# A change to a kernel

A Trainium2 kernel in raw Bass. Each change is traced through the code before it is run; then its result is given, and at the end why.

## The inputs

The reference program's inputs, by name, type and shape:

~~~text
x: float32 [64, 128, 256]
ctx_1024: float32 [64, 128, 256]
g_xattn: float32 [2]
g_ffn: float32 [2]
L0_ffn_w1: float32 [1024, 256]
L0_ffn_conv_w: float32 [1024, 1, 3]
L0_ffn_conv_b: float32 [1024]
L0_ffn_w2: float32 [256, 1024]
L1_xattn_Wq: float32 [256, 256]
L1_xattn_Wk: float32 [256, 256]
L1_xattn_Wv: float32 [256, 256]
L1_ffn_gate_weight: float32 [8, 256]
L1_ffn_e_score_correction_bias: float32 [8]
L1_ffn_gate_proj: float32 [8, 128, 256]
L1_ffn_up_proj: float32 [8, 128, 256]
L1_ffn_down_proj: float32 [8, 256, 128]
~~~

## The kernel

This version passes the check below. Parts that the changes do not touch are left out, as marked.

~~~python
from contextlib import ExitStack
import concourse.bass as bass
from concourse import mybir
F32 = mybir.dt.float32
F16 = mybir.dt.float16
ALU = mybir.AluOpType
ACT = mybir.ActivationFunctionType
AX = mybir.AxisListType
P = 128
TILES = 64
D = 256
DC = D // P
HEADS = 16
DH = D // HEADS
SLOT = 4 * DH
VW = 2 * DH
HG = 4
NG = HEADS // HG
PAIRS = HEADS // 2
UNROLL = 8
HID = 1024
HC = HID // P
GT = 4
# ... lines 24 to 28 left out
WS = 32.0
XS = 64.0
LN_EPS = 1e-5
MAGIC = 12582912.0
def reach(engine, semaphore, value):
    if isinstance(value, int) and value <= 0:
        return
    engine.wait_ge(semaphore, value)
# ... lines 37 to 41 left out
            step(j * period + u, u)
    for i in range(count, count + tail):
        step(i, i % period)
def head_of(g, k):
    return 8 * (g // 2) + 2 * k + g % 2, g % 2
def inside(t, count):
# ... lines 48 to 78 stand in the diff
            pool.wait_ge(const_made, 1)
            nc.gpsimd.affine_select(out=m.ident32[:, :], in_=m.ident32[:, :], pattern=[[-1, P]], compare_op=ALU.is_equal,
                                    fill=0.0, base=0, channel_multiplier=1).then_inc(const_made, 1)
            pool.wait_ge(const_made, 2)
# ... lines 83 to 100 stand in the diff
            def _(sp):
# ... lines 102 to 126 stand in the diff
        hi = ctx.enter_context(nc.sbuf_tensor("proj_hi", [P, 3, DC, D], F16))
        lo = ctx.enter_context(nc.sbuf_tensor("proj_lo", [P, 3, DC, D], F16))
        loaded, hi_ok, lo_ok, turned, copied = (sem(f"proj_{n}") for n in ("loaded", "hi_ok", "lo_ok", "turned", "copied"))
        def start_loads(sp):
            for n, name in enumerate(("L1_xattn_Wq", "L1_xattn_Wk", "L1_xattn_Wv")):
                sp.dma_start(raw[:, n, :, :], io[name].rearrange("(c p) d -> p c d", p=P)).then_inc(loaded, 16)
        deviation_stage(nc, m, sem, "deviation", start_loads)
        block = ctx.enter_context(nc.Block())
        @block.vector
        def _(dve):
            dve.wait_ge(loaded, 48)
            dve.wait_ge(hi_ok, 1)
            nc.vector.scalar_tensor_tensor(out=lo[:], in0=raw[:], scalar=WS, in1=hi[:], op0=ALU.mult, op1=ALU.subtract).then_inc(lo_ok, 1)
            for n in range(4):
                dve.wait_ge(turned, n + 1)
                dst = (w_hi, w_lo)[n // 2][:, n % 2, :]
                nc.vector.tensor_copy(dst, psum[n % 2][:, 0:6 * P]).then_inc(copied, 1)
            dve.wait_ge(copied, 4)
        @block.scalar
        def _(act):
            act.wait_ge(loaded, 48)
            nc.scalar.activation(hi[:], raw[:], ACT.Copy, scale=WS).then_inc(hi_ok, 1)
        @block.gpsimd
        def _(pool):
            make_spread(pool)
        @block.tensor
        def _(pe):
            for n in range(4):
                pe.wait_ge((hi_ok, lo_ok)[n // 2], 1)
                reach(pe, copied, n - 1)
                src = (hi, lo)[n // 2]
                for k in range(6):
                    last = nc.tensor.transpose(psum[n % 2][:, k * P:(k + 1) * P],
                                               src[:, k // 2, k % 2, (n % 2) * P:(n % 2 + 1) * P], m.ident16[:, :])
                last.then_inc(turned, 1)
# ... lines 162 to 165 left out
        def _(sp):
            sp.nop()
def attention_stage(nc, io, m, layer, sem_scope):
    L = layer
    scale = WS if layer else 1.0
    TL, SL, EL, VL = (n + L for n in (1, 2, 3, 4))
    FL, last_lag = VL + 1, VL + 2
    head = UNROLL * (-(-last_lag // UNROLL))
    with ExitStack() as ctx:
        held = []
        ctx.callback(recycle, nc, held)
        def sem(name):
            held.append(nc.alloc_semaphore(f"a{layer}_{name}"))
            return held[-1]
        def sb(name, shape, dt):
            return ctx.enter_context(nc.sbuf_tensor(f"a{layer}_{name}", shape, dt))
        def bank(name, dt=F32):
            return ctx.enter_context(nc.psum_tensor(f"a{layer}_{name}", [P, 2048 // (4 if dt == F32 else 2)], dt))
        def banks(name):
            return ctx.enter_context(nc.psum_tensor(f"a{layer}_{name}", [P, 2 * HG * P], F32))
        if layer:
            turn = q_bank = k_bank = bank("turn", F16)
        else:
            q_bank, k_bank = bank("turn0", F16), bank("turn1", F16)
# ... lines 190 to 192 left out
        def make_spread(pool):
            nc.gpsimd.memset(spread[:], scale * scale).then_inc(spread_made, 1)
            pool.wait_ge(spread_made, 1)
            nc.gpsimd.affine_select(out=spread[:], in_=spread[:], pattern=[[-1, PAIRS], [0, P]],
                                    compare_op=ALU.is_equal, fill=0.0, base=0, channel_multiplier=1).then_inc(spread_made, 1)
            pool.wait_ge(spread_made, 2)
            nc.gpsimd.affine_select(out=spread[:], in_=spread[:], pattern=[[-1, PAIRS], [0, P]],
                                    compare_op=ALU.not_equal, fill=scale * scale, base=-SLOT, channel_multiplier=1).then_inc(spread_made, 1)
            pool.wait_ge(spread_made, 3)
        if layer:
# ... lines 203 to 210 stand in the diff
        else:
            out_t = bank("out_t")
        KR, VR = 2, (4 if layer else UNROLL)
        q_stack = sb("q_stack", [P, 2, HEADS, 4, DH], F16)
        k_stack = sb("k_stack", [P, KR, HEADS, 4, DH], F16)
        q_turned = sb("q_turned", [P, 4, HEADS // 2, P], F16)
        k_turned = sb("k_turned", [P, 4, HEADS // 2, P], F16)
        normed = sb("normed", [P, 2, D], F32)
        v_pad = sb("v_pad", [P, VR, HEADS, VW], F32)
        exp32 = sb("exp32", [P, 2, NG, HG * P], F32)
        out_t_sb = sb("out_t_sb", [P, NG, P], F32)
        maxes = sb("maxes", [P, HEADS], F32)
        neg_max = sb("neg_max", [P, 2, 2, SLOT], F16)
        neg_max_t = sb("neg_max_t", [P, 2, P], F16)
        rsum = sb("rsum", [P, HEADS], F32)
# ... lines 226 to 231 stand in the diff
        q_turn, k_turn, m_turn = sem("q_turn"), sem("k_turn"), sem("m_turn")
        q_copied, k_copied, m_copied = sem("q_copied"), sem("k_copied"), sem("m_copied")
        scores_ok, max_ok, neg_ok = sem("scores_ok"), sem("max_ok"), sem("neg_ok")
        scores_t_ok, exp_ok, v_ok = sem("scores_t_ok"), sem("exp_ok"), sem("v_ok")
        values_ok, evicted, out_ok, rsum_ok, out_read, fin_ok = (sem(n) for n in (
            "values_ok", "evicted", "out_ok", "rsum_ok", "out_read", "fin_ok"))
# ... lines 238 to 259 stand in the diff
                def _(sp):
                    sp.wait_ge(cl_ok, 3 * EXPERTS)
                    load_experts(nc, sp, io, m)
            heads = lambda ap: ap.rearrange("p (h d) -> p h d", h=HEADS)
            twice = lambda ap: ap.rearrange("p (h a d) -> p h a d", h=HEADS, a=1).broadcast_to([P, HEADS, 2, DH])
            block_of = lambda g: 2 * (g % 2) + g // 2
# ... lines 266 to 268 left out
            def _(pe):
# ... lines 270 to 273 left out
                def do_scores(t, u, p):
                    if p == 0:
                        reach(pe, q_copied, t + 1)
                        reach(pe, k_copied, t + 1)
                    reach(pe, max_ok, t * 2 + p)
                    for k in range(HG):
                        for half in range(2):
                            h, _ = head_of(2 * p + half, k)
                            r = SLOT * half
                            last = nc.tensor.matmul(score[:, column(half, k)], q_turned[r:r + SLOT, u % 4, h // 2, :],
                                                    k_turned[r:r + SLOT, u % 4, h // 2, :], start=True, stop=True)
                    last.then_inc(scores_ok, 1)
                def do_scores_t(t, u, p):
# ... lines 287 to 301 left out
                def do_values(t, u):
# ... lines 303 to 313 left out
                    last.then_inc(values_ok, 1)
                def turn_out(t):
                    reach(pe, evicted, t + 1)
                    if not layer:
                        reach(pe, out_read, t)
                    for n in range(NG):
                        last = nc.tensor.transpose(out[:, n * P:(n + 1) * P], out_t_sb[:, n, :], m.ident32[:, :])
                    last.then_inc(out_ok, 1)
                def turn_stack(dst, stack, signal):
                    for n in range(PAIRS):
# ... lines 324 to 329 stand in the diff
                        reach(pe, nl_ok, t + 1)
                        reach(pe, cl_ok, t + 1)
                        reach(pe, k_copied, t - 1)
                        for n in range(4 * DC):
                            last = nc.tensor.transpose(turn[:, n * P:(n + 1) * P],
                                                       split[:, u % 2, n // DC, (n % DC) * P:(n % DC + 1) * P], m.ident16[:, :])
                        last.then_inc(s_turn, 1)
                    def project(dst, first, cols, u, source, signal):
                        for n, (part, w) in enumerate(parts):
                            for c in range(DC):
                                last = nc.tensor.matmul(dst[:, 0:cols], split_t[:, u % 2, (part + source) * DC + c, :],
                                                        w[:, c, first:first + cols], start=(n == 0 and c == 0), stop=(n == 2 and c == DC - 1))
                        last.then_inc(signal, 1)
                def step(i, u):
# ... lines 344 to 361 stand in the diff
                            reach(pe, s_copied, i)
                        elif not layer:
                            reach(pe, q_copied, i - TL)
# ... lines 365 to 392 stand in the diff
            @block.vector
            def _(dve):
                def take_max(t, p):
# ... lines 396 to 401 stand in the diff
                    uT, uS, uE, uF = ((u - lag) % UNROLL for lag in (TL, SL, EL, FL))
                    if run_exps:
                        reach(dve, m_turn, i - (EL - 1))
                        nc.vector.tensor_copy(neg_max_t[:, uE % 2, :], neg_turned).then_inc(m_copied, 1)
                    if run_project:
                        reach(dve, s_turn, i)
                        reach(dve, kv_proj, i - 2)
                        nc.vector.tensor_copy(split_t[:, (u - 1) % 2, :, :], turn[:, :].rearrange("p (n k) -> p n k", k=P)).then_inc(s_copied, 1)
                    if run_scores:
                        reach(dve, neg_ok, i - SL)
                        take_max(i - SL, 0)
                    if run_turn:
# ... lines 414 to 457 stand in the diff
                        nc.vector.bn_stats(m.stats[:, t, :], m.x[:, t, :])
                run_steps(dve, step, UNROLL, head, TILES, last_lag)
            @block.scalar
            def _(act):
                nc.scalar.preload_act_table(ACT.Exp)
                def do_exp(t, u, p):
                    reach(act, scores_t_ok, t * 2 + (p + 1))
                    if p == 0:
                        reach(act, values_ok, t - 1)
                    nc.scalar.activation(exp32[:, u % 2, 2 * p:2 * p + 2, :], score_t[:, :].rearrange("p (g n) -> p g n", g=2), ACT.Exp,
                                         scale=DH ** -0.5 / (scale * scale)).then_inc(exp_ok, 1)
# ... lines 469 to 481 stand in the diff
                            reach(act, k_turn, i - 1)
                            nc.scalar.activation(k_stack[:, u % KR, :, 0:3:2, :], twice(m.ctx[:, i, :]), ACT.Copy).then_inc(kh_ok, 1)
                    if layer and inside(i - 1, TILES):
# ... lines 485 to 502 stand in the diff
                        nc.scalar.activation(k_stack[:, (u - 1) % 2, :, 0:3:2, :], twice(kv_ps[:, 0:D]), ACT.Relu).then_inc(kh_ok, 1)
                    if inside(i - VL, TILES):
                        t = i - VL
# ... lines 506 to 511 stand in the diff
                def step(i, u):
                    if inside(i, TILES):
                        if layer:
                            reach(pool, ch_ok, i + 1)
                            nc.gpsimd.tensor_tensor(split[:, u % 2, 3, :], m.ctx[:, i, :], split[:, u % 2, 1, :],
                                                    ALU.subtract).then_inc(cl_ok, 1)
                        else:
                            reach(pool, kh_ok, i + 1)
                            nc.gpsimd.tensor_tensor(k_stack[:, u % KR, :, 1, :], heads(m.ctx[:, i, :]), k_stack[:, u % KR, :, 0, :],
                                                    ALU.subtract).then_inc(kl_ok, 1)
                            nc.gpsimd.tensor_tensor(v_pad[:, u % VR, :, 0:DH], heads(m.ctx[:, i, :]),
                                                    gate[:, 0:1, None].broadcast_to([P, HEADS, DH]), ALU.mult).then_inc(v_ok, 1)
                            reach(pool, qh_ok, i + 1)
# ... lines 525 to 530 stand in the diff
                    if inside(i - FL, TILES):
                        t = i - FL
                        reach(pool, out_read, t + 1)
                        nc.gpsimd.tensor_tensor(m.x[:, t, :], m.x[:, t, :], mixed[:, (u - FL) % 2, :], ALU.add).then_inc(fin_ok, 1)
                run_steps(pool, step, UNROLL, head, TILES, last_lag)
def bitnet_stage(nc, io, m):
    lag, head = 3, 4
    with ExitStack() as ctx:
        def sem(name):
            return ctx.enter_context(nc.semaphore(f"b_{name}"))
        def sb(name, shape, dt=F32):
            return ctx.enter_context(nc.sbuf_tensor(f"b_{name}", shape, dt))
        def bank(name, dt=F32):
            return ctx.enter_context(nc.psum_tensor(f"b_{name}", [P, 2048 // (4 if dt == F32 else 2)], dt))
# ... lines 545 to 555 left out
        with ExitStack() as prep:
            raw = [prep.enter_context(nc.sbuf_tensor(f"b_raw{n}", [P, 2048], F32)) for n in range(2)]
# ... lines 558 to 563 left out
            def start_loads(sp):
                sp.dma_start(raw[0][:].rearrange("p (c d) -> p c d", c=HC), io["L0_ffn_w1"].rearrange("(c p) d -> p c d", p=P)).then_inc(w1_in, 16)
                sp.dma_start(raw[1][:].rearrange("p (c d) -> p c d", c=DC), io["L0_ffn_w2"].rearrange("(c p) d -> p c d", p=P)).then_inc(w_in, 16)
                with nc.allow_non_contiguous_dma(reason="small"):
                    sp.dma_start(taps[:], io["L0_ffn_conv_w"].rearrange("(c p) a k -> p c (a k)", p=P)).then_inc(taps_in, 16)
                    sp.dma_start(conv_b[:], io["L0_ffn_conv_b"].rearrange("(c p) -> p c", p=P)).then_inc(taps_in, 16)
            deviation_stage(nc, m, sem, "deviation", start_loads)
# ... lines 571 to 614 left out
        normed = sb("normed", [P, GT, D])
# ... lines 616 to 633 left out
        with nc.Block() as block:
# ... lines 635 to 789 left out
            def _(act):
                nc.scalar.preload_act_table(ACT.Silu)
                def split(j):
# ... lines 793 to 795 left out
                def step(j, u):
                    for c in range(HC + 3):
                        if c < HC and inside(j - 1, GROUPS):
# ... lines 799 to 803 left out
                            nc.scalar.activation(hidden[:, (u - 1) % 2, c, :], hid[c % 2][:, :], ACT.Identity, scale=taps[:, c, 1:2],
                                                 bias=conv_b[:, c:c + 1])
# ... lines 806 to 851 left out
def expert_stage(nc, io, m):
    lag, head = 2, 2
    with ExitStack() as ctx:
        def sem(name):
            return ctx.enter_context(nc.semaphore(f"e_{name}"))
        def sb(name, shape, dt=F32):
            return ctx.enter_context(nc.sbuf_tensor(f"e_{name}", shape, dt))
        def bank(name, dt=F32):
            return ctx.enter_context(nc.psum_tensor(f"e_{name}", [P, 2048 // (4 if dt == F32 else 2)], dt))
# ... lines 861 to 863 left out
        wt = {name: sb(f"{name}_t", [P, 2, DC, EXPERTS * P], F16) for name in ("gate", "up")}
        down_t = sb("down_t", [P, 2, EXPERTS, D], F16)
        router = sb("router", [P, 2, DC, EXPERTS], F16)
        bias = m.router_bias
# ... lines 868 to 871 left out
        with ExitStack() as prep:
            raw, raw_r, loaded = m.expert_raw, m.router_raw, m.expert_loaded
# ... lines 874 to 900 left out
            def _(act):
                for n in range(4):
                    if n < 3:
                        act.wait_ge(loaded[n], 16 if n < 2 else 32)
                        nc.scalar.activation(hi[n][:], raw[n], ACT.Copy, scale=WS).then_inc(hi_made, 1)
                    for c in range(DC if n else 0):
                        act.wait_ge(hi_turned, 2 * (n - 1) + c + 1)
                        dst, blocks = turned_to(n - 1, 0, c)
                        nc.scalar.activation(dst, blocks(turn[c][:, :]), ACT.Copy).then_inc(hi_copied, 1)
                act.wait_ge(hi_copied, 6)
# ... lines 911 to 931 left out
            def _(pe):
                for n in range(3):
                    for part, (made, turned, copied, dst, src) in enumerate((
                            (hi_made, hi_turned, hi_copied, turn, hi), (lo_made, lo_turned, lo_copied, turn_lo, lo))):
                        pe.wait_ge(made, n + 1)
                        for c in range(DC):
                            reach(pe, copied, 2 * n + c - 1)
                            for e in range(EXPERTS):
                                last = nc.tensor.transpose(dst[c][:, e * P:(e + 1) * P], src[n][:, e, c * P:(c + 1) * P], m.ident16[:, :])
                            last.then_inc(turned, 1)
        normed = sb("normed", [P, GT, D])
# ... lines 943 to 963 left out
        with nc.Block() as block:
            @block.sync
            def _(sp):
                view = io["out"].rearrange("b s d -> s b d")
                def step(j, u):
                    if inside(j - 2, GROUPS):
                        t = j - 2
                        reach(sp, fin_ok, t + 1)
                        sp.dma_start(view[:, (t * GT):(t * GT) + GT, :] if isinstance(t, int) else view[:, bass.ds(t * GT, GT), :],
                                     m.x[:, (t * GT):(t * GT) + GT, :] if isinstance(t, int) else m.x[:, bass.ds(t * GT, GT), :]).then_inc(stored, 16)
                run_steps(sp, step, 2, head, GROUPS, lag)
                sp.wait_ge(stored, 16 * GROUPS)
# ... lines 976 to 1049 left out
            def _(dve):
# ... lines 1051 to 1064 left out
                def route(j, piece):
# ... lines 1066 to 1070 left out
                    def ranks(values, count, above, equal, before, rank):
                        theirs = values[:, :, None, :].broadcast_to([P, GT, count, count])
                        own = values[:, :, :, None].broadcast_to([P, GT, count, count])
                        first = before[:, None, :, :].broadcast_to([P, GT, count, count])
# ... lines 1075 to 1132 left out
            def _(act):
                nc.scalar.preload_act_table(ACT.Sigmoid)
                def step(j, u):
# ... lines 1136 to 1139 left out
                    for e in range(EXPERTS):
# ... lines 1141 to 1145 left out
                        if inside(j - 1, GROUPS):
                            reach(act, act3_ok, n + 1)
                            reach(act, down_ok, n - 1)
                            nc.scalar.activation(a_parts[:, e % 2, 0, :], act3[:, e % 2, :], ACT.Copy).then_inc(ahi_ok, 1)
# ... lines 1150 to 1155 left out
            def _(pool):
                def step(j, u):
                    if inside(j, GROUPS):
                        reach(pool, hi_ok, j + 1)
                        nc.gpsimd.tensor_tensor(n_parts[:, 1, :, :], normed[:], n_parts[:, 0, :, :], ALU.subtract).then_inc(lo_ok, 1)
                    for e in range(EXPERTS):
                        if inside(j - 1, GROUPS):
                            reach(pool, ahi_ok, (j - 1) * EXPERTS + (e + 1))
                            nc.gpsimd.tensor_tensor(a_parts[:, e % 2, 1, :], act3[:, e % 2, :], a_parts[:, e % 2, 0, :],
                                                    ALU.subtract).then_inc(alo_ok, 1)
                run_steps(pool, step, 2, head, GROUPS, lag)
def build_program(nc, io):
    with ExitStack() as ctx:
        m = Shared()
        def sb(name, shape, dt=F32):
            return ctx.enter_context(nc.sbuf_tensor(name, shape, dt))
        def sem(name):
            return ctx.enter_context(nc.semaphore(name))
        m.x = sb("x", [P, TILES, D])
        m.gates, m.tanh_gates = sb("gates", [P, 4]), sb("tanh_gates", [P, 4])
        m.ident32, m.ident16 = sb("ident32", [P, P]), sb("ident16", [P, P], F16)
        m.ones32 = sb("ones32", [P, P])
        m.stats = sb("stats", [P, TILES, 6])
        m.mean2 = sb("mean", [P, TILES])
        m.root = sb("root", [P, TILES])
        m.rstd2 = sb("rstd", [P, TILES])
        m.rstd, m.mean = m.rstd2[:, :], m.mean2[:, :]
        m.router_raw, m.router_bias = sb("router_raw", [P, DC, EXPERTS]), sb("router_bias", [P, EXPERTS])
# ... lines 1184 to 1190 stand in the diff
        m.rstd, m.mean = m.rstd2[:, :], m.mean2[:, :]
        attention_stage(nc, io, m, 1, sem)
        deviation_stage(nc, m, sem, "dev3")
        m.rstd, m.mean = (v[:, :].rearrange("p (j k) -> p j k", k=GT) for v in (m.rstd2, m.mean2))
        expert_stage(nc, io, m)
_INS = ["x", "ctx_1024", "g_xattn", "g_ffn", "L0_ffn_w1", "L0_ffn_conv_w", "L0_ffn_conv_b", "L0_ffn_w2",
        "L1_xattn_Wq", "L1_xattn_Wk", "L1_xattn_Wv", "L1_ffn_gate_weight", "L1_ffn_e_score_correction_bias",
        "L1_ffn_gate_proj", "L1_ffn_up_proj", "L1_ffn_down_proj"]
def kernel(**inputs):
# ... lines 1200 to 1204 left out
    arrays, io = {}, {}
    for name in _INS:
        a = np.ascontiguousarray(inputs[name])
        arrays[f"in_{name}"] = a
        io[name] = nc.dram_tensor(f"in_{name}", a.shape, mb.dt.from_np(a.dtype), kind="ExternalInput").ap()
    io["out"] = nc.dram_tensor("out", (TILES, P, D), mb.dt.float32, kind="ExternalOutput").ap()
# ... lines 1211 to 1213 left out
~~~

## The check

Each version is built for the chip and then run in the instruction-level simulator with its race detector on. The run must end, and the outputs must be finite and agree with the reference within bounds. A version can fail by a data race, a semaphore race, a deadlock, NaN or inf, wrong values, a read of memory that it has not written, or a refusal by the build. The simulator fills memory that was never written with NaN and refuses most reads of bytes that still belong to an earlier tile. The race detector takes semaphore waits and drains, with what follows from them, as order. Queue order serves between TensorE's matmuls and transposes, except in the row-tile case below; on another engine it does not order a compute instruction's write after an earlier compute instruction's read, whatever the distance. It also counts as data races, when nothing orders them, two engines on one PSUM bank and 32-partition quadrant, reads included; two matmuls from different row tiles of one tiling mode into one bank and quadrant; and two Pool instructions in which different Q7 cores both read or both write the same 16 partitions, the cores being counted from each operand's start partition. A wait on an engine's compute instruction covers its earlier compute instructions. Most reads of SBUF or PSUM bytes last written under another tensor's name are refused, padding included.

## Change 1, to the kernel above

~~~diff
--- before.py
+++ after.py
@@ -48,31 +48,39 @@
     return not isinstance(t, int) or 0 <= t < count
 class Shared:
     pass
-def load_stage(nc, io, m, sem):
-    chunks = 4
-    per = TILES // chunks
-    x_in = [sem(f"x_loaded{c}") for c in range(chunks)]
-    ctx_in = m.ctx_in = [sem(f"ctx_loaded{c}") for c in range(chunks)]
-    gates_in = sem("gates_loaded")
-    const_made = sem("constants_made")
-    tanh_made = sem("tanh_made")
+X_CUTS = (0, 16, 32, 48, 60, TILES)
+CTX_CUTS = (0, UNROLL, 32, TILES)
+def start_stage(nc, io, m, sem, fill_constants, make_spread):
+    x_in = [sem(f"x_loaded{c}") for c in range(len(X_CUTS) - 1)]
+    m.ctx_in = [sem(f"ctx_loaded{c}") for c in range(len(CTX_CUTS) - 1)]
+    gates_in, tanh_made, const_made = sem("gates_loaded"), sem("tanh_made"), sem("constants_made")
+    counted = sem("x_counted")
+    steps = deviation_signals(sem, "first")
     x_view = io["x"].rearrange("b s d -> s b d")
     ctx_view = io["ctx_1024"].rearrange("b s d -> s b d")
     with nc.Block() as block:
         @block.sync
         def _(sp):
-            for c in range(chunks):
-                sp.dma_start(m.x[:, c * per:(c + 1) * per, :], x_view[:, c * per:(c + 1) * per, :]).then_inc(x_in[c], 16)
-            for c in range(chunks):
-                sp.dma_start(m.ctx[:, c * per:(c + 1) * per, :], ctx_view[:, c * per:(c + 1) * per, :]).then_inc(ctx_in[c], 16)
-            sp.wait_ge(ctx_in[0], 16)
+            def load_x(c):
+                a, b = X_CUTS[c:c + 2]
+                sp.dma_start(m.x[:, a:b, :], x_view[:, a:b, :]).then_inc(x_in[c], 16)
+            def load_ctx(c):
+                a, b = CTX_CUTS[c:c + 2]
+                sp.dma_start(m.ctx[:, a:b, :], ctx_view[:, a:b, :]).then_inc(m.ctx_in[c], 16)
+            for c in range(len(x_in) - 1):
+                load_x(c)
+            load_ctx(0)
+            load_x(len(x_in) - 1)
+            for c in range(1, len(m.ctx_in)):
+                load_ctx(c)
         @block.scalar
         def _(act):
             act.dma_start(m.gates[:, 0:2], io["g_xattn"].rearrange("(a n) -> a n", a=1).broadcast_to([P, 2])).then_inc(gates_in, 16)
             act.dma_start(m.gates[:, 2:4], io["g_ffn"].rearrange("(a n) -> a n", a=1).broadcast_to([P, 2])).then_inc(gates_in, 16)
             act.wait_ge(gates_in, 32)
             nc.scalar.activation(m.tanh_gates[:, :], m.gates[:, :], ACT.Tanh).then_inc(tanh_made, 1)
-            act.wait_ge(tanh_made, 1)
+            nc.scalar.preload_act_table(ACT.Sqrt)
+            deviation_root(nc, act, m, steps)
         @block.gpsimd
         def _(pool):
             nc.gpsimd.memset(m.ident32[:, :], 1.0).then_inc(const_made, 1)
@@ -83,18 +91,42 @@
             nc.gpsimd.tensor_copy(m.ident16[:, :], m.ident32[:, :]).then_inc(const_made, 1)
             nc.gpsimd.memset(m.ones32[:, :], 1.0).then_inc(const_made, 1)
             pool.wait_ge(const_made, 4)
+            make_spread(pool)
         @block.vector
         def _(dve):
-            for c in range(chunks):
+            fill_constants(dve, tanh_made)
+            for c in range(len(x_in)):
                 dve.wait_ge(x_in[c], 16)
-                with dve.Fori(c * per // UNROLL, (c + 1) * per // UNROLL) as j:
-                    for u in range(UNROLL):
-                        nc.vector.bn_stats(m.stats[:, j * UNROLL + u, :], m.x[:, j * UNROLL + u, :])
+                for t in range(X_CUTS[c], X_CUTS[c + 1]):
+                    last = nc.vector.bn_stats(m.stats[:, t, :], m.x[:, t, :])
+            last.then_inc(counted, 1)
+            dve.wait_ge(counted, 1)
+            deviation_chain(nc, dve, m, steps)
+def deviation_signals(sem, name):
+    steps = Shared()
+    steps.joined, steps.biased, steps.rooted, steps.inverted = (sem(f"{name}_{n}") for n in ("joined", "biased", "rooted", "inverted"))
+    return steps
+def deviation_chain(nc, dve, m, steps):
+    even_mean, even_dev, odd_mean, odd_dev = (m.stats[:, :, k] for k in (1, 2, 4, 5))
+    nc.vector.tensor_tensor(m.mean2[:, :], even_mean, odd_mean, ALU.add).then_inc(steps.joined, 1)
+    nc.vector.tensor_tensor(m.root[:, :], even_mean, odd_mean, ALU.subtract).then_inc(steps.joined, 1)
+    nc.vector.tensor_tensor(m.rstd2[:, :], even_dev, odd_dev, ALU.add).then_inc(steps.joined, 1)
+    dve.wait_ge(steps.joined, 3)
+    nc.vector.tensor_scalar(m.mean2[:, :], m.mean2[:, :], 0.5, None, ALU.mult).then_inc(steps.joined, 1)
+    nc.vector.scalar_tensor_tensor(out=m.root[:, :], in0=m.root[:, :], scalar=D / 4.0, in1=m.root[:, :],
+                                   op0=ALU.mult, op1=ALU.mult).then_inc(steps.joined, 1)
+    dve.wait_ge(steps.joined, 5)
+    nc.vector.tensor_tensor(m.rstd2[:, :], m.rstd2[:, :], m.root[:, :], ALU.add).then_inc(steps.joined, 1)
+    dve.wait_ge(steps.joined, 6)
+    nc.vector.tensor_scalar(m.rstd2[:, :], m.rstd2[:, :], 1.0 / D, LN_EPS, ALU.mult, ALU.add).then_inc(steps.biased, 1)
+    dve.wait_ge(steps.rooted, 1)
+    nc.vector.reciprocal(m.rstd2[:, :], m.root[:, :]).then_inc(steps.inverted, 1)
+    dve.wait_ge(steps.inverted, 1)
+def deviation_root(nc, act, m, steps):
+    act.wait_ge(steps.biased, 1)
+    nc.scalar.activation(m.root[:, :], m.rstd2[:, :], ACT.Sqrt).then_inc(steps.rooted, 1)
 def deviation_stage(nc, m, sem, name, start_loads=None):
-    joined = sem(f"{name}_joined")
-    biased = sem(f"{name}_biased")
-    rooted = sem(f"{name}_rooted")
-    inverted = sem(f"{name}_inverted")
+    steps = deviation_signals(sem, name)
     with nc.Block() as block:
         if start_loads is not None:
             @block.sync
@@ -102,25 +134,10 @@
                 start_loads(sp)
         @block.vector
         def _(dve):
-            even_mean, even_dev, odd_mean, odd_dev = (m.stats[:, :, k] for k in (1, 2, 4, 5))
-            nc.vector.tensor_tensor(m.mean2[:, :], even_mean, odd_mean, ALU.add).then_inc(joined, 1)
-            nc.vector.tensor_tensor(m.root[:, :], even_mean, odd_mean, ALU.subtract).then_inc(joined, 1)
-            nc.vector.tensor_tensor(m.rstd2[:, :], even_dev, odd_dev, ALU.add).then_inc(joined, 1)
-            dve.wait_ge(joined, 3)
-            nc.vector.tensor_scalar(m.mean2[:, :], m.mean2[:, :], 0.5, None, ALU.mult).then_inc(joined, 1)
-            nc.vector.scalar_tensor_tensor(out=m.root[:, :], in0=m.root[:, :], scalar=D / 4.0, in1=m.root[:, :],
-                                           op0=ALU.mult, op1=ALU.mult).then_inc(joined, 1)
-            dve.wait_ge(joined, 5)
-            nc.vector.tensor_tensor(m.rstd2[:, :], m.rstd2[:, :], m.root[:, :], ALU.add).then_inc(joined, 1)
-            dve.wait_ge(joined, 6)
-            nc.vector.tensor_scalar(m.rstd2[:, :], m.rstd2[:, :], 1.0 / D, LN_EPS, ALU.mult, ALU.add).then_inc(biased, 1)
-            dve.wait_ge(rooted, 1)
-            nc.vector.reciprocal(m.rstd2[:, :], m.root[:, :]).then_inc(inverted, 1)
-            dve.wait_ge(inverted, 1)
+            deviation_chain(nc, dve, m, steps)
         @block.scalar
         def _(act):
-            act.wait_ge(biased, 1)
-            nc.scalar.activation(m.root[:, :], m.rstd2[:, :], ACT.Sqrt).then_inc(rooted, 1)
+            deviation_root(nc, act, m, steps)
 def projection_weights(nc, io, m, w_hi, w_lo, psum, make_spread, sem):
     with ExitStack() as ctx:
         raw = ctx.enter_context(nc.sbuf_tensor("proj_raw", [P, 3, DC, D], F32))
@@ -203,8 +220,6 @@
             w_hi, w_lo = sb("w_hi", [P, DC, 3 * D], F16), sb("w_lo", [P, DC, 3 * D], F16)
             halves = [score[:, n * HG * P:(n + 1) * HG * P].bitcast(F16) for n in range(2)]
             projection_weights(nc, io, m, w_hi, w_lo, halves, make_spread, sem)
-        else:
-            deviation_stage(nc, m, sem, "deviation")
         out = bank("out")
         if layer:
             q_ps, kv_ps, out_t = bank("q_ps"), bank("kv_ps"), out
@@ -226,6 +241,8 @@
         mixed = sb("mixed", [P, 2, D], F32)
         gate = sb("gate", [P, 1], F32)
         if layer:
+            sign, shift = sb("sign", [P, 1], F32), sb("shift", [P, TILES], F32)
+        if layer:
             split = sb("split", [P, 2, 4, D], F16)
             split_t = sb("split_t", [P, 2, 4 * DC, P], F16)
         made, nf_ok, qh_ok, ql_ok, kh_ok, kl_ok = (sem(n) for n in ("made", "nf_ok", "qh_ok", "ql_ok", "kh_ok", "kl_ok"))
@@ -238,22 +255,34 @@
         if layer:
             nh_ok, nl_ok, ch_ok, cl_ok = sem("nh_ok"), sem("nl_ok"), sem("ch_ok"), sem("cl_ok")
             s_turn, s_copied, q_proj, kv_proj = sem("s_turn"), sem("s_copied"), sem("q_proj"), sem("kv_proj")
-        with nc.Block() as block:
-            @block.vector
-            def _(dve):
-                nc.vector.memset(q_stack[:, :, :, 3, :], 0.0).then_inc(made, 1)
-                nc.vector.memset(neg_max[:], 0.0).then_inc(made, 1)
-                nc.vector.memset(k_stack[:, :, :, 3, :], 0.0).then_inc(made, 1)
-                nc.vector.memset(v_pad[:], 0.0).then_inc(made, 1)
-                dve.wait_ge(made, 4)
-                nc.vector.memset(k_stack[:, :, :, 3, 0:1], 1.0).then_inc(made, 1)
-                nc.vector.memset(v_pad[:, :, :, DH:DH + 1], 1.0).then_inc(made, 1)
-                nc.vector.tensor_scalar(gate[:], m.tanh_gates[:, layer:layer + 1], 1.0 / scale, None, ALU.mult).then_inc(made, 1)
-                dve.wait_ge(made, 7)
-            if not layer:
-                @block.gpsimd
-                def _(pool):
-                    make_spread(pool)
+        def fill_constants(dve, tanh_made=None):
+            nc.vector.memset(q_stack[:, :, :, 3, :], 0.0).then_inc(made, 1)
+            nc.vector.memset(neg_max[:], 0.0).then_inc(made, 1)
+            nc.vector.memset(k_stack[:, :, :, 3, :], 0.0).then_inc(made, 1)
+            nc.vector.memset(v_pad[:], 0.0).then_inc(made, 1)
+            dve.wait_ge(made, 4)
+            nc.vector.memset(k_stack[:, :, :, 3, 0:1], 1.0).then_inc(made, 1)
+            nc.vector.memset(v_pad[:, :, :, DH:DH + 1], 1.0).then_inc(made, 1)
+            if tanh_made is not None:
+                dve.wait_ge(tanh_made, 1)
+            nc.vector.tensor_scalar(gate[:], m.tanh_gates[:, layer:layer + 1], 1.0 / scale, None, ALU.mult).then_inc(made, 1)
+            dve.wait_ge(made, 7)
+            if layer:
+                nc.vector.scalar_tensor_tensor(out=shift[:], in0=m.mean, scalar=-1.0, in1=m.rstd, op0=ALU.mult, op1=ALU.mult).then_inc(made, 1)
+                nc.vector.tensor_scalar(sign[:], gate[:], 0.0, 2.0, ALU.is_ge, ALU.mult).then_inc(made, 1)
+                dve.wait_ge(made, 9)
+                nc.vector.tensor_scalar(sign[:], sign[:], 1.0, None, ALU.subtract).then_inc(made, 1)
+                dve.wait_ge(made, 10)
+                nc.vector.tensor_tensor(gate[:], gate[:], sign[:], ALU.mult).then_inc(made, 1)
+                nc.vector.tensor_scalar(v_pad[:, :, :, DH:DH + 1], v_pad[:, :, :, DH:DH + 1], sign[:, 0:1], None, ALU.mult).then_inc(made, 1)
+                dve.wait_ge(made, 12)
+        if layer:
+            with nc.Block() as block:
+                @block.vector
+                def _(dve):
+                    fill_constants(dve)
+        else:
+            start_stage(nc, io, m, sem_scope, fill_constants, make_spread)
         with nc.Block() as block:
             if layer:
                 @block.sync
@@ -324,6 +353,13 @@
                         last = nc.tensor.transpose(dst[:, n * P:(n + 1) * P], stack[:, 2 * n:2 * n + 2, :, :].rearrange("p h a d -> p (h a d)"),
                                                    m.ident16[:, :])
                     last.then_inc(signal, 1)
+                def turn_k(t, u):
+                    reach(pe, kl_ok, t + 1)
+                    if layer:
+                        reach(pe, q_copied, t + 1)
+                    else:
+                        reach(pe, k_copied, t)
+                    turn_stack(k_bank, k_stack[:, u % KR, :, :, :], k_turn)
                 if layer:
                     parts = ((0, w_hi), (0, w_lo), (2, w_hi))
                     def turn_split(t, u):
@@ -344,18 +380,20 @@
                     run_turn, run_scores, run_exps, run_values, run_out = (inside(i - lag, TILES) for lag in (TL, SL, EL, VL, FL))
                     run_project = layer and inside(i - 1, TILES)
                     uT, uS, uE, uV = ((u - lag) % UNROLL for lag in (TL, SL, EL, VL))
+                    if run_scores:
+                        do_scores(i - SL, uS, 0)
                     if run_exps:
                         if layer and inside(i - 2, TILES):
                             reach(pe, ql_ok, i - 1)
                         turn_maxima(i - EL, uE)
                     if run_project:
                         turn_split(i - 1, (u - 1) % UNROLL)
-                    if run_scores:
-                        do_scores(i - SL, uS, 0)
+                    if run_exps:
+                        do_scores_t(i - EL, uE, 0)
                     if layer and run_out:
                         turn_out(i - FL)
-                    if run_exps:
-                        do_scores_t(i - EL, uE, 0)
+                    if run_turn and not layer:
+                        turn_k(i - TL, uT)
                     if run_turn:
                         reach(pe, ql_ok, i - (TL - 1))
                         if run_project:
@@ -365,28 +403,24 @@
                             if run_exps:
                                 reach(pe, m_copied, i - (EL - 1))
                         turn_stack(q_bank, q_stack[:, uT % 2, :, :, :], q_turn)
-                    if run_scores:
-                        do_scores(i - SL, uS, 1)
-                    if not layer and run_out:
-                        turn_out(i - FL)
                     if run_project:
                         reach(pe, s_copied, i)
                         reach(pe, ql_ok, i - 1)
                         if run_exps:
                             reach(pe, m_copied, i - (EL - 1))
                         project(q_ps, 0, D, (u - 1) % UNROLL, 0, q_proj)
-                    if run_turn:
-                        reach(pe, kl_ok, i - (TL - 1))
-                        if layer:
-                            reach(pe, q_copied, i - (TL - 1))
-                        else:
-                            reach(pe, k_copied, i - TL)
-                        turn_stack(k_bank, k_stack[:, uT % KR, :, :, :], k_turn)
+                    if run_scores:
+                        do_scores(i - SL, uS, 1)
+                    if run_exps:
+                        do_scores_t(i - EL, uE, 1)
+                    if run_turn and layer:
+                        turn_k(i - TL, uT)
+                    if not layer and run_out:
+                        turn_out(i - FL)
                     if run_project:
                         reach(pe, v_ok, i - 1)
+                        reach(pe, kl_ok, i - 1)
                         project(kv_ps, D, 2 * D, (u - 1) % UNROLL, 1, kv_proj)
-                    if run_exps:
-                        do_scores_t(i - EL, uE, 1)
                     if run_values:
                         do_values(i - VL, uV)
                 run_steps(pe, step, UNROLL, head, TILES, last_lag)
@@ -396,6 +430,16 @@
                     reach(dve, scores_ok, t * 2 + (p + 1))
                     nc.vector.tensor_reduce(maxes[:, p * PAIRS:(p + 1) * PAIRS], score[:, :].rearrange("p (h k) -> p h k", k=P),
                                             AX.X, ALU.max).then_inc(max_ok, 1)
+                def divide(t, u):
+                    reach(dve, out_ok, t + 1)
+                    sums = out[:, :].rearrange("p (n d) -> p n d", d=VW)
+                    nc.vector.reciprocal(rsum[:, :], sums[:, :, DH]).then_inc(rsum_ok, 1)
+                    reach(dve, rsum_ok, t + 1)
+                    reach(dve, fin_ok, t - 1)
+                    nc.vector.tensor_tensor(mixed[:, u % 2, :].rearrange("p (n r d) -> p r n d", r=2, d=DH),
+                                            out[:, :].rearrange("p (r n d) -> p r n d", r=2, d=VW)[:, :, :, 0:DH],
+                                            rsum[:, :].rearrange("p (r n) -> p r n", r=2)[:, :, :, None].broadcast_to([P, 2, PAIRS, DH]),
+                                            ALU.mult).then_inc(out_read, 1)
                 def step(i, u):
                     run_front, run_project = inside(i, TILES), layer and inside(i - 1, TILES)
                     run_turn, run_scores, run_exps, run_fin = (inside(i - lag, TILES) for lag in (TL, SL, EL, FL))
@@ -414,44 +458,28 @@
                         reach(dve, q_turn, i - (TL - 1))
                         nc.vector.tensor_copy(q_turned[:, uT % 4, :, :], q_bank[:, :].rearrange("p (n k) -> p n k", k=P)).then_inc(q_copied, 1)
                     if layer and inside(i - 2, TILES):
-                        reach(dve, kh_ok, i - 1)
+                        reach(dve, v_ok, i - 1)
                         nc.vector.scalar_tensor_tensor(out=k_stack[:, (u - 2) % 2, :, 1, :], in0=heads(kv_ps[:, 0:D]), scalar=0.0,
                                                        in1=k_stack[:, (u - 2) % 2, :, 0, :], op0=ALU.max, op1=ALU.subtract).then_inc(kl_ok, 1)
-                        reach(dve, values_ok, i - 5)
-                        nc.vector.tensor_scalar(v_pad[:, (u - 2) % VR, :, 0:DH], heads(kv_ps[:, D:2 * D]), 0.0, gate[:, 0:1],
-                                                ALU.max, ALU.mult).then_inc(v_ok, 1)
-                    if run_fin:
-                        t = i - FL
-                        reach(dve, out_ok, t + 1)
-                        sums = out[:, :].rearrange("p (n d) -> p n d", d=VW)
-                        nc.vector.reciprocal(rsum[:, :], sums[:, :, DH]).then_inc(rsum_ok, 1)
-                    if run_front:
-                        if layer:
-                            reach(dve, nh_ok, i - 1)
-                            reach(dve, nl_ok, i - 1)
-                        else:
-                            reach(dve, qh_ok, i - 1)
-                            reach(dve, ql_ok, i - 1)
+                    if not layer and run_front:
+                        reach(dve, qh_ok, i - 1)
+                        reach(dve, ql_ok, i - 1)
                         nc.vector.tensor_scalar(normed[:, u % 2, :], m.x[:, i, :], m.mean[:, bass.ds(i, 1)], m.rstd[:, bass.ds(i, 1)],
                                                 ALU.subtract, ALU.mult).then_inc(nf_ok, 1)
-                    if run_fin:
-                        reach(dve, rsum_ok, t + 1)
-                        reach(dve, fin_ok, t - 1)
-                        nc.vector.tensor_tensor(mixed[:, uF % 2, :].rearrange("p (n r d) -> p r n d", r=2, d=DH),
-                                                out[:, :].rearrange("p (r n d) -> p r n d", r=2, d=VW)[:, :, :, 0:DH],
-                                                rsum[:, :].rearrange("p (r n) -> p r n", r=2)[:, :, :, None].broadcast_to([P, 2, PAIRS, DH]),
-                                                ALU.mult).then_inc(out_read, 1)
+                    if layer and run_fin:
+                        divide(i - FL, uF)
                     if run_scores:
                         take_max(i - SL, 1)
+                        reach(dve, max_ok, (i - SL) * 2 + 2)
+                        nc.vector.tensor_scalar(neg_max[:, uS % 2, :, 0:PAIRS].rearrange("p r (a k) -> p r a k", k=HG),
+                                                maxes[:, :].rearrange("p (a r k) -> p r a k", r=2, k=HG), -1.0 / (scale * scale), None,
+                                                ALU.mult).then_inc(neg_ok, 1)
                     if run_project:
                         reach(dve, qh_ok, i)
                         nc.vector.scalar_tensor_tensor(out=q_stack[:, (u - 1) % 2, :, 2, :], in0=heads(q_ps[:, 0:D]), scalar=0.0,
                                                        in1=q_stack[:, (u - 1) % 2, :, 0, :], op0=ALU.max, op1=ALU.subtract).then_inc(ql_ok, 1)
-                    if run_scores:
-                        reach(dve, max_ok, (i - SL) * 2 + 2)
-                        nc.vector.tensor_scalar(neg_max[:, uS % 2, :, 0:PAIRS].rearrange("p r (a k) -> p r a k", k=HG),
-                                                maxes[:, :].rearrange("p (a r k) -> p r a k", r=2, k=HG), -1.0 / (scale * scale), None,
-                                                ALU.mult).then_inc(neg_ok, 1)
+                    if not layer and run_fin:
+                        divide(i - FL, uF)
                     if inside(i - last_lag, TILES):
                         t = i - last_lag
                         reach(dve, fin_ok, t + 1)
@@ -469,13 +497,16 @@
                 def step(i, u):
                     run_exps = inside(i - EL, TILES)
                     uE = (u - EL) % UNROLL
-                    if not layer and isinstance(i, int) and i == head - 1:
-                        for loaded in m.ctx_in[1:]:
+                    if not layer and isinstance(i, int) and i in (0, head - 1):
+                        for loaded in m.ctx_in[1:] if i else m.ctx_in[:1]:
                             act.wait_ge(loaded, 16)
                     if run_exps:
                         do_exp(i - EL, uE, 0)
                     if inside(i, TILES):
                         if layer:
+                            reach(act, nl_ok, i - 1)
+                            nc.scalar.activation(normed[:, u % 2, :], m.x[:, i, :], ACT.Identity, scale=m.rstd[:, bass.ds(i, 1)],
+                                                 bias=shift[:, bass.ds(i, 1)]).then_inc(nf_ok, 1)
                             reach(act, s_turn, i - 1)
                             nc.scalar.activation(split[:, u % 2, 1, :], m.ctx[:, i, :], ACT.Copy).then_inc(ch_ok, 1)
                         else:
@@ -485,18 +516,17 @@
                         reach(act, q_proj, i)
                         reach(act, q_turn, i - 2)
                         nc.scalar.activation(q_stack[:, (u - 1) % 2, :, 0:2, :], twice(q_ps[:, 0:D]), ACT.Relu).then_inc(qh_ok, 1)
-                    if layer and inside(i, TILES):
-                        reach(act, nf_ok, i + 1)
-                        nc.scalar.activation(split[:, u % 2, 0, :], normed[:, u % 2, :], ACT.Copy).then_inc(nh_ok, 1)
-                    if run_exps:
+                    if run_exps and layer:
+                        do_exp(i - EL, uE, 1)
+                    if inside(i - TL, TILES):
+                        reach(act, k_turn, i - (TL - 1))
+                        nc.scalar.activation(k_turned[:, (u - TL) % 4, :, :], k_bank[:, :].rearrange("p (n k) -> p n k", k=P), ACT.Copy).then_inc(k_copied, 1)
+                    if run_exps and not layer:
                         do_exp(i - EL, uE, 1)
                     if not layer and inside(i, TILES):
                         reach(act, nf_ok, i + 1)
                         reach(act, q_turn, i - 1)
                         nc.scalar.activation(q_stack[:, u % 2, :, 0:2, :], twice(normed[:, u % 2, :]), ACT.Copy).then_inc(qh_ok, 1)
-                    if inside(i - TL, TILES):
-                        reach(act, k_turn, i - (TL - 1))
-                        nc.scalar.activation(k_turned[:, (u - TL) % 4, :, :], k_bank[:, :].rearrange("p (n k) -> p n k", k=P), ACT.Copy).then_inc(k_copied, 1)
                     if layer and inside(i - 1, TILES):
                         reach(act, kv_proj, i)
                         reach(act, k_turn, i - 2)
@@ -506,6 +536,9 @@
                         reach(act, values_ok, t + 1)
                         reach(act, out_ok, t)
                         nc.scalar.activation(out_t_sb[:].rearrange("p n k -> p (n k)"), out_t[:, :], ACT.Copy).then_inc(evicted, 1)
+                    if layer and inside(i - 1, TILES):
+                        nc.scalar.activation(v_pad[:, (u - 1) % VR, :, 0:DH], heads(kv_ps[:, D:2 * D]), ACT.Relu,
+                                             scale=gate[:, 0:1]).then_inc(v_ok, 1)
                 run_steps(act, step, UNROLL, head, TILES, last_lag)
             @block.gpsimd
             def _(pool):
@@ -525,6 +558,9 @@
                             nc.gpsimd.tensor_tensor(q_stack[:, u % 2, :, 2, :], heads(normed[:, u % 2, :]), q_stack[:, u % 2, :, 0, :],
                                                     ALU.subtract).then_inc(ql_ok, 1)
                     if layer and inside(i, TILES):
+                        reach(pool, nf_ok, i + 1)
+                        nc.gpsimd.tensor_tensor(split[:, u % 2, 0, :], normed[:, u % 2, :], m.ones32[:, 0:1].broadcast_to([P, D]),
+                                                ALU.mult).then_inc(nh_ok, 1)
                         reach(pool, nh_ok, i + 1)
                         nc.gpsimd.tensor_tensor(split[:, u % 2, 2, :], normed[:, u % 2, :], split[:, u % 2, 0, :],
                                                 ALU.subtract).then_inc(nl_ok, 1)
@@ -1184,7 +1220,6 @@
         m.ctx = sb("ctx", [P, TILES, D])
         m.expert_raw = [m.ctx[:, n * EXPERTS:(n + 1) * EXPERTS, :] for n in range(3)]
         m.expert_loaded = [sem(f"expert_loaded{n}") for n in range(4)]
-        load_stage(nc, io, m, sem)
         attention_stage(nc, io, m, 0, sem)
         m.rstd, m.mean = (v[:, :].rearrange("p (j k) -> p j k", k=GT) for v in (m.rstd2, m.mean2))
         bitnet_stage(nc, io, m)
~~~

### Trace

1. Hunks in order.
- `load_stage` becomes `start_stage`: cuts `X_CUTS` and `CTX_CUTS`, semaphores `counted` and `first_*`. It takes in the first deviation chain, `fill_constants` and `make_spread`.
- `deviation_stage` is split into helpers with the same instructions.
- The layer 0 call of `deviation_stage` is removed.
- New layer 1 tiles `sign` [P,1] and `shift` [P,64].
- `fill_constants` gains five layer 1 instructions, so `made` reaches 12.
- `turn_k` is added and the PE step is reordered. The kv `project` gains a `kl_ok` wait.
- DVE: `divide` is added, the `kh_ok` wait becomes `v_ok`, the layer 1 `normed` and `v_pad` writes leave, and `neg_max` moves up.
- ACT: ctx waits, the layer 1 `normed` write, a reorder, and the `v_pad` write with `Relu`.
- Pool: the write of `split[:, u % 2, 0, :]`.
- The `load_stage` call is removed.

2. Start stage.
- The x chunks 0-16, 16-32, 32-48, 48-60 and 60-64 each have their own semaphore, awaited at 16.
- `counted` rides on the last `bn_stats` and covers the earlier ones before the chain reads `m.stats`.
- `gate` reads `m.tanh_gates` after `dve.wait_ge(tanh_made, 1)`.
- ACT reads ctx tiles 0 to 7 after `ctx_in[0]` at i=0. `head` is 8, so the other chunks are awaited at i=7, before tile 8.
- Pool's ctx reads follow `kh_ok`. All closed.

3. Layer 1 values.
- `shift` = -mean·rstd, so `rstd*x + shift` is the norm.
- `gate` becomes |g|, and Relu(|g|·v) = |g|·relu(v). The ones column becomes `sign`, so dividing by sign·sum restores the sign.
- The `made` waits at 9, 10 and 12 match the increments.
- Pool's multiply has operands in SBUF only, all starting at partition 0.

4. Does layer 1 deadlock? Lags are TL=2, SL=3, EL=4, VL=5, FL=6. Step i, in order:
- PE scores0 needs `q_copied` and `k_copied` of step i-1.
- PE `turn_maxima` needs `ql_ok` i-1 (DVE step i-1). `turn_split(i-1)` needs Pool step i-1.
- PE scores_t0, then `turn_out`, which needs `evicted` of ACT step i-1.
- PE turn q needs `s_copied` i, which DVE gives after `m_turn` and `s_turn`.
- PE project q, scores1 (needs `max_ok` from `take_max` 0), scores_t1.
- PE `turn_k` needs `kl_ok` i-1. DVE step i gives it after `v_ok` i-1, the last ACT instruction of step i-1.
- PE project kv, then values.
- ACT step i waits on `q_proj`, `scores_t_ok`, `k_turn`, `kv_proj` and `values_ok`, in PE's order.
No cycle appears in the printed waits. The waits inside `do_scores_t`, `do_values` and `turn_maxima` are left out.

5. Bank `kv_ps`.
- ACT reads it for `kh_ok` and `v_ok` of tile i-1 after `reach(act, kv_proj, i)`.
- DVE reads tile i-2 after `v_ok` i-1, which covers ACT's k read as well.
- PE rewrites it after `v_ok` i-1 and `kl_ok` i-1.
- ACT's next read follows that `kv_proj`, so the two readers never overlap.

6. Slot `v_pad[(u-1) % 4]`, now written by ACT. The removed wait is `values_ok, i - 5`.
- Tile T=i-1 replaces tile T-4=i-5, which `do_values(i-5)` reads. That needs `values_ok` ≥ i-4.
- The evict just above waits `values_ok` t+1 with t=i-5, which is i-4.
- At i=5, tile 4 takes slot 0 after `values_ok` 1. At i=64, the wait is 60, for tile 59. For i<5 the slot is fresh. Closed by the evict's wait.

7. Layer 1 `normed` and `split`.
- ACT writes `normed[u % 2]` after `nl_ok` i-1, Pool's last read of tile i-2.
- Pool writes `split[u%2, 0]` after `nf_ok` i+1. The reader to clear is `turn_split(i-2)`, which signals `s_turn` i-1.
- ACT waits `s_turn` i-1 after the `normed` instruction but before `ch_ok` i+1, and Pool's step opens with `reach(pool, ch_ok, i + 1)`. The order is carried through that wait.

8. Bank `out`, layer 1 (`out_t` is `out`).
- `divide(i-6)` reads after `out_ok`.
- `do_values(i-5)` writes at the end of PE step i. Its waits are left out.
- ACT evicts after `values_ok`.
- The next `turn_out` waits `evicted`.
- `rsum` is rewritten after the previous `divide` read it. In layer 1, `reach(dve, neg_ok, i - SL)` waits on a later DVE instruction and covers it up to step 66.
- In steps 68 and 69 of layer 1 the cover must come through `out_ok`, `evicted` and `values_ok`, back to the unprinted `do_values` waits.

9. The same `rsum` question in layer 0. Lags are TL=1, SL=2, EL=3, VL=4, FL=5.
- `divide` now stands after `neg_max` and the q block in the DVE step.
- The multiply of tile t-1 reads `rsum` in step i-1, and the reciprocal of tile t writes it in step i.
- Between them, `reach(dve, max_ok, (i - SL) * 2 + 2)` waits on a later DVE instruction while `run_scores` holds, i ≤ 65.
- In all steps, `turn_out(t)` has `reach(pe, out_read, t)` and `divide` waits `out_ok` t+1. Closed.

10. Layer 0 PE order: scores0, maxima, scores_t0, `turn_k`, turn q, scores1, scores_t1, `turn_out`, values.
- `turn_k(t=i-1)` waits `kl_ok` i and `k_copied` i-1, both from earlier steps.
- Turn q waits `ql_ok` i and `q_copied` i-1. The indentation in the hunk places `m_copied` under the `elif not layer` branch, so `neg_turned` appears to share `q_bank`.
- `turn_maxima` must then follow `q_copied` i-1. `do_scores(i-2, p=0)` waits `q_copied` t+1 = i-1 and now stands before it.
- At i=66 scores no longer run. The last q copy (64) was awaited at i=65.
- `k_bank` is read by ACT only, after `k_turn`.

11. Layer 0 cycles.
- DVE `divide(i-5)` needs `out_ok` from PE step i, after scores_t1. That needs at most exp0 of ACT step i, which needs scores_t0 and, from PE step i-1, `values_ok`.
- ACT order is exp0, kh, k copy (`k_turn` i), exp1, qh (`nf_ok` i+1, DVE mid-step), evict.
- PE step i+1 `turn_maxima` needs `neg_ok`, given before `divide`. No cycle forms.

12. `k_turned[(u-TL) % 4]`.
- Tile T replaces T-4, last read by scores_t of T-4, two steps earlier.
- PE issues `turn_k(T)` after those reads, and the wait on `k_turn` covers earlier PE instructions.
- `q_turned` is covered likewise by `q_turn`.

13. Bank `turn`, layer 1.
- `turn_split(t=i-1)` waits `k_copied` t-1 = i-2, ACT's copy of tile i-3 in step i-1.
- Turn q waits `s_copied` i, and `turn_k` waits `q_copied` i-1.
- In the tail at i=65, turn q has no `s_copied` wait, but `do_scores(62, 0)` waited `k_copied` 63, the last ACT read. Ordered.

14. Bank `q_ps`, layer 1. The `ql_ok` and `m_copied` waits suggest it holds `neg_turned`; that definition is left out.
- `turn_maxima` follows `ql_ok` i-1, which follows `qh_ok`.
- Project q follows `m_copied`.
- `neg_max[uS % 2]` of tile T replaces T-2. DVE waited `m_turn` i-3 at the start of the step, covering tile i-4 and earlier, so tile i-5.
- `maxes` is rewritten after `neg_ok`.

15. `mixed` keeps `reach(dve, fin_ok, t - 1)`. `k_stack` and `q_stack` writes keep their `k_turn` and `q_turn` waits. The ACT `scale` and `bias` pointers now take `bass.ds(i, 1)` inside the loop; the Trainium skill does not say whether a register offset there is limited. The two new layer 1 tiles hold 260 bytes per partition.

16. No certain fault was found. The riskiest new access is ACT's `v_pad` write, closed by `reach(act, values_ok, t + 1)` in the evict. Residual risks, in rank: a race behind the unprinted PE waits after the reorder, then a refusal over the dynamic ACT pointers. The forecast is a pass.

Verdict before the run: it passes the check (chance of passing: 66 in 100).

### Result

The version passed the check. It also gave the right result on a Trainium2 chip.

## Why change 1 passed

A near version failed with a data race:

~~~text
PsumBankConflict: PSUM bank conflict (core 0): DVE READ(a1_kv_ps) and the earlier Activation READ(a1_kv_ps) both use PSUM bank 7, partitions 0-31, and nothing orders them: the earlier instruction is Activation instruction #846 and engine DVE is only synchronized with Activation instructions through #845.
Prior Instruction I-8428 : ACT Activation out=[dt.float32@a1_v_pad_set:[[2048, 128], [32, 16], [1, 16]]] in=[dt.float32@a1_kv_ps_set+256:[[512, 128], [1, 256]], 0, dt.float32@a1_gate_set:[[1, 128], [1, 1]], 0] func=ActivationFunctionType.Relu  update:S[a1_v_ok]++1
[cut]
~~~

From that version to this one:

~~~diff
--- before.py
+++ after.py
@@ -459,5 +459,5 @@
                         nc.vector.tensor_copy(q_turned[:, uT % 4, :, :], q_bank[:, :].rearrange("p (n k) -> p n k", k=P)).then_inc(q_copied, 1)
                     if layer and inside(i - 2, TILES):
-                        reach(dve, kh_ok, i - 1)
+                        reach(dve, v_ok, i - 1)
                         nc.vector.scalar_tensor_tensor(out=k_stack[:, (u - 2) % 2, :, 1, :], in0=heads(kv_ps[:, 0:D]), scalar=0.0,
                                                        in1=k_stack[:, (u - 2) % 2, :, 0, :], op0=ALU.max, op1=ALU.subtract).then_inc(kl_ok, 1)
~~~

The weakest place is bank `kv_ps` in layer 1. The change moves the `v_pad` write to ACT, so ACT now reads that bank twice per tile: columns `0:D` for `kh_ok`, then `D:2 * D` for `v_ok`. DVE reads `kv_ps[:, 0:D]` of the same tile in the next step.

The deciding rule is in the check and in the Trainium skill, "PSUM — Partial Sum Buffer": two engines on one bank and quadrant collide, even read against read on disjoint columns. The message agrees with it.

`reach(dve, v_ok, i - 1)` keeps it right. `v_ok` reaches i-1 on ACT's last read of tile i-2, and that wait also covers the earlier `kh_ok` write of `k_stack` that DVE reads. ACT's next read follows `kv_proj` i, which PE gives after `reach(pe, kl_ok, i - 1)`.

The near version kept `reach(dve, kh_ok, i - 1)`. The message names ACT's `Relu` into `a1_v_pad` (#846, `a1_v_ok`) as unordered with DVE's read of `a1_kv_ps`, DVE being synchronized only through #845. The original kernel has that same wait, and it sufficed because the `kh_ok` instruction was ACT's only printed read of the bank, while DVE itself read the v half. The near version on a chip: not run; by the skill page an overlap raises `PSUM_COLLISION`.

The trace in hindsight. The forecast was right. Step 5 decided it: it tied DVE's read of `kv_ps` to `v_ok` i-1 and ACT's next read to `kv_proj`, the pair in the near version's message. Step 16 named the `v_pad` slot as the riskiest access instead.

Step 12 holds in "two steps earlier": ACT writes tile i-TL, tile T-4 is i-TL-4, and its scores_t ran in step i-TL-4+EL = i-2 while tile T is written in step i. 

Steps 4, 8, 10 and 14 rested on left-out lines or an inferred place of `neg_turned`. The pass settles those races for the checker, and the build accepted the `bass.ds(i, 1)` pointers doubted in step 15.

To carry over. When a read of a PSUM tile moves to another engine, list every reader of that bank again and check that each other engine that uses the same bank and quadrant is ordered after the last read, by waits or drains and what follows from them, not only after the instruction that produces its data; disjoint columns give no protection.
